# A change to a kernel

A Trainium2 kernel in Tile. Each change is traced through the code before it is run; then its result is given, and at the end why.

## The inputs

From the reference program:

~~~python
kernel_name = 'mk_seq_postln_d2_jaxref_r8_34c032'
~~~

The reference program's inputs, by name, type and shape:

~~~text
L0_attn_hidden_states: float32 [2, 512, 512]
L0_attn_Wq: float32 [4096, 512]
L0_attn_bq: float32 [4096]
L0_attn_Wk: float32 [1024, 512]
L0_attn_bk: float32 [1024]
L0_attn_Wv: float32 [1024, 512]
L0_attn_bv: float32 [1024]
L0_attn_Wo: float32 [512, 4096]
L0_attn_M: float32 [8, 128, 128]
L0_attn_z: float32 [8, 128]
L0_ffn_w_gate: float32 [1376, 512]
L0_ffn_w_up: float32 [1376, 512]
L0_ffn_w_down: float32 [512, 1376]
L1_attn_Wqkv: float32 [512, 384]
L1_attn_bqkv: float32 [384]
L1_attn_Wo: float32 [128, 512]
L1_attn_bo: float32 [512]
L1_ffn_w_gate: float32 [1376, 512]
L1_ffn_w_up: float32 [1376, 512]
L1_ffn_w_down: float32 [512, 1376]
~~~

## The kernel

This version passes the check below. Parts that the changes do not touch are left out, as marked.

~~~python
import math
from contextlib import ExitStack
import concourse.bass as bass
import concourse.tile as tile
from concourse import mybir
from concourse.bass import ts
from concourse.masks import make_identity
from concourse._compat import with_exitstack
F32 = mybir.dt.float32
F32R = mybir.dt.float32r
I32, I16, I8 = mybir.dt.int32, mybir.dt.int16, mybir.dt.int8
PE = mybir.EngineType.PE
AF = mybir.ActivationFunctionType
ALU = mybir.AluOpType
AX = mybir.AxisListType
PSUM = bass.MemoryType.PSUM
P = 128
B, S, HID = 2, 512, 512
NT = S // P
NK = HID // P
NH, G, D = 8, 4, 128
INTER = 1376
CHUNKS = [(i, min(P, INTER - i)) for i in range(0, INTER, P)]
GROUPS = [4, 4, 3]
LN_EPS = 1e-5
DEN_EPS = 1e-6
LAST = HID - 1
SQ = 32
LEAD = 6
LENT = 3
EARLY = 2
TOP12 = -4096
BELOW_HALF = 0.5 - 2.0**-13
@with_exitstack
def kernel_body(
    ctx: ExitStack,
    tc: tile.TileContext,
    x_in: bass.AP,
    wq_in: bass.AP,
    bq_in: bass.AP,
    wo0_in: bass.AP,
    m_in: bass.AP,
    z_in: bass.AP,
# ... lines 44 to 53 left out
):
    nc = tc.nc
    ctx.enter_context(tc.manual_schedule(engines={mybir.EngineType.Pool}))
    const = ctx.enter_context(tc.tile_pool(name="const", bufs=1))
    wffn = ctx.enter_context(tc.tile_pool(name="wffn", bufs=1))
    xp = ctx.enter_context(tc.tile_pool(name="xp", bufs=8))
    xtp = ctx.enter_context(tc.tile_pool(name="xtp", bufs=2))
    small = ctx.enter_context(tc.tile_pool(name="small", bufs=4))
    ps = ctx.enter_context(tc.tile_pool(name="ps", bufs=8, space=PSUM))
    ident = const.tile([P, P], F32, tag="ident", name="ident")
    ones = const.tile([P, P], F32, tag="ones", name="ones")
    wqkv = const.tile([P, NK, 3 * D], F32, tag="wqkv", name="wqkv")
    bv = const.tile([P, D], F32, tag="bv", name="bv")
    wo1 = const.tile([D, HID], F32, tag="wo1", name="wo1")
    bo = const.tile([P, HID], F32, tag="bo", name="bo")
    fill = const.tile([P, 16], F32, tag="fill", name="fill")
    nc.gpsimd.memset(fill[0:1, 0:1], 0.0)
    def psum(name):
        return ps.tile([P, 512], F32, tag="mm", name=name)
    xs = [[], []]
    def load_x(b, tiles=range(NT)):
        for t in tiles:
            x = xp.tile([P, HID], F32, tag="x", name=f"x_{b}_{t}")
            eng = nc.scalar if b == 0 and t == 1 else nc.sync
            eng.dma_start(x, x_in[b, ts(t, P), :])
            xs[b].append(x)
    load_x(0, range(2))
    bq = const.tile([D, NH], F32, tag="bq", name="bq")
    z = const.tile([D, NH], F32, tag="z", name="z")
    nc.vector.memset(ones, 1.0)
    make_identity(nc, ident)
    ln_eps = const.tile([P, 1], F32, tag="ln_eps", name="ln_eps")
    nc.vector.memset(ln_eps, LN_EPS)
    minus_half = const.tile([P, 1], F32, tag="minus_half", name="minus_half")
    nc.vector.memset(minus_half, -0.5)
    den_eps = const.tile([P, 1], F32, tag="den_eps", name="den_eps")
    nc.vector.memset(den_eps, DEN_EPS)
    below_half = const.tile([P, 1], F32, tag="below_half", name="below_half")
    nc.vector.memset(below_half, -BELOW_HALF)
    rise = psum("rise")
    for _ in range(8):
        nc.tensor.matmul(rise[:, :P], ones, ones, start=True, stop=True)
    copies = []
    def transposed(rows, name, in_turn=False):
        xt = xtp.tile([P, NK, S], F32, tag="xt", name=f"xt_{name}")
# ... lines 99 to 110 left out
    def layernorm_stats(row, name):
        st = small.tile([P, 6], F32, tag="st", name=f"st_{name}")
        taken[name] = nc.vector.bn_stats(st, row)
        mv = small.tile([P, 2], F32, tag="mv", name=f"mv_{name}", bufs=8)
        nc.vector.bn_aggr(mv, st)
        return root(mv, name)
    def root(mv, name):
        rstd = small.tile([P, 1], F32, tag="rstd", name=f"rstd_{name}", bufs=8)
        nc.gpsimd.tensor_tensor(rstd, mv[:, 1:2], ln_eps, ALU.add)
        nc.gpsimd.tensor_tensor(rstd, rstd, minus_half, ALU.pow)
        return mv, rstd
    def layernorm_apply(out, row, stats):
        mv, rstd = stats
        nc.vector.tensor_scalar(
            out, row, mv[:, 0:1], rstd, ALU.subtract, ALU.mult
        )
    def cut_to_12(y):
        yi = y.bitcast(I32)
        nc.vector.tensor_single_scalar(yi, yi, TOP12, ALU.bitwise_and)
    cut_off = {}
    def truncated_parts(pool, y, n, name):
        a = pool.tile([P, S], I8, tag="tr_a", name=f"ta_{name}")
        b = pool.tile([P, S], I16, tag="tr_b", name=f"tb_{name}")
        nc.scalar.activation(a[:n], y, AF.Relu, bias=below_half[:n])
        cut_off[name] = nc.scalar.activation(
            b[:n], y, AF.Relu, bias=below_half[:n], scale=-1.0
        )
        return a, b
    def largest(blocks, name):
        k = len(blocks)
        mx = small.tile([P, k], F32, tag=f"mx{k}", name=f"mx_{name}", bufs=1)
        for i, w in enumerate(blocks):
            nc.vector.reduce_max(mx[:, i : i + 1], w, AX.X)
        return mx
    def over_partitions(mx, name):
        k = mx.shape[-1]
        pm = psum(f"pmx_{name}")
        nc.tensor.transpose(pm[:k, :P], mx, ident)
        top = small.tile([k, 1], F32, tag=f"top{k}", name=f"top_{name}", bufs=1)
        nc.vector.reduce_max(top, pm[:k, :P], AX.X)
        dg = small.tile([k, k], F32, tag=f"dg{k}", name=f"dg_{name}", bufs=1)
        nc.vector.tensor_scalar_mul(dg, ident[:k, :k], top)
        return dg
    def scales(dg, name):
        k = dg.shape[-1]
        pb = psum(f"pbc_{name}")
        nc.tensor.matmul(pb[:, :k], ones[:k, :], dg, start=True, stop=True)
        sc = const.tile([P, k], F32, tag=f"sc_{name}", name=f"sc_{name}")
        nc.vector.tensor_scalar(sc, pb[:, :k], 1e-30, 3e38, ALU.max, ALU.min)
        inv = const.tile([P, k], F32, tag=f"inv_{name}", name=f"inv_{name}")
        nc.vector.reciprocal(inv, sc)
        return sc, inv
    def compare(junk, t, w, sc, count):
        nc.vector.scalar_tensor_tensor(
            junk, t, sc, w, ALU.mult, ALU.not_equal, accum_out=count
        )
    def total(counts, name):
        tot = small.tile([P, 1], F32, tag="tot", name=f"tot_{name}", bufs=1)
        nc.vector.reduce_sum(tot, counts, AX.X)
        return tot
    def verdict(tot, sc, name):
        k = sc.shape[-1]
        pf = psum(f"pf_{name}")
        nc.tensor.matmul(pf[:, :1], ones, tot, start=True, stop=True)
        yes = small.tile([P, 1], F32, tag="yes", name=f"yes_{name}", bufs=1)
        nc.vector.tensor_scalar(yes, pf[:, :1], 0.0, None, ALU.is_equal)
        no = small.tile([P, 1], F32, tag="no", name=f"no_{name}", bufs=1)
        nc.vector.tensor_scalar(no, pf[:, :1], 0.0, None, ALU.not_equal)
        both = const.tile([P, k + 1], F32, tag=f"eff_{name}", name=f"eff_{name}")
        flag = both[0:1, k : k + 1].bitcast(I32)
        nc.vector.tensor_copy(flag, yes[0:1, 0:1])
        eff = both[:, :k]
        nc.vector.tensor_scalar(eff, sc, yes, no, ALU.mult, ALU.add)
        return flag, eff
    def branch(flag):
        return nc.values_load(flag[0:1, 0:1], engines=[PE], min_val=0, max_val=1)
    def up_weights(gu_in, name, chunks=range(len(CHUNKS))):
        gus = []
        for c in chunks:
            i, n = CHUNKS[c]
            gu = wffn.tile([P, 2, NK, n], F32, tag=f"gu{c}", name=f"gu{name}_{c}")
            at = 2 * HID * i
            nc.sync.dma_start(
                gu.rearrange("p a k i -> p (a k i)"),
                gu_in[at : at + 2 * HID * n].rearrange("(p f) -> p f", p=P),
            )
            gus.append(gu)
        return gus
    def down_weights(wd_in, name):
        wds = []
        for c, (i, n) in enumerate(CHUNKS):
            wd = wdp.tile([P, HID], F32, tag=f"wd{c}", name=f"wd{name}_{c}")
            nc.sync.dma_start(wd[:n], wd_in[i : i + n, :])
            if n < P:
                nc.gpsimd.memset(wd[n:], 0.0)
            wds.append(wd)
        return wds
    def split(b, xt=None):
        hi = xtp.tile([P, NK, S], F32, tag="xt", name=f"xh_{b}").bitcast(F32R)
        los = [pair_tile(f"xl_{b}_{i}").bitcast(F32R) for i in range(2)]
        his = [hi[:, k, :] for k in range(NK)]
        los = [los[k // 2][:, k % 2, :] for k in range(NK)]
        def block(k):
            h, l = his[k], los[k]
            if xt is None:
                rows = psum(f"pt_f0{b}_{k}")
                for t in range(NT):
                    nc.tensor.transpose(rows[:, ts(t, P)], xs[b][t][:, ts(k, P)], ident)
            else:
                rows = xt[:, :, k, :]
                h, l = (u.rearrange("p (t q) -> p t q", t=NT) for u in (h, l))
            return (
                nc.scalar.copy(h, rows),
                nc.vector.tensor_sub(l, rows, h.bitcast(F32)),
            )
        return his + los, block
    def move_squares(squares, xt):
        src = squares.rearrange("p t (k i) -> p (t k) i", k=NK)
        dst = xt.rearrange("p t k i -> p (t k) i")
        for i in range(P // SQ):
            for j in range(P // SQ):
                eng = nc.gpsimd if i == j else nc.scalar if i == (j + 2) % 4 > 0 else nc.sync
                dma = eng.dma_start(dst[ts(j, SQ), :, ts(i, SQ)], src[ts(i, SQ), :, ts(j, SQ)])
                if eng is nc.sync:
                    last = dma
        return last
    wop = ctx.enter_context(tc.tile_pool(name="wop", bufs=6))
    def pair_tile(name):
        return wop.tile([P, 2, HID], F32, tag="wo", name=name)
    BIG = 4096.0
    UPPER = 1.0 - 2.0**-13
    def units(tile):
        return [tile[:, i, :] for i in range(tile.shape[1])]
    def exact_weights(w, parts):
        g, l, d = parts
        nc.scalar.activation(g, w, AF.Copy, scale=UPPER / BIG)
        nc.vector.scalar_tensor_tensor(l, g.bitcast(F32), -BIG, w, ALU.mult, ALU.add)
        nc.vector.tensor_sub(d, l.bitcast(F32), g.bitcast(F32))
    def upper_lower(src, h, m):
        return (
            nc.scalar.activation(h, src, AF.Copy, scale=UPPER),
            nc.vector.tensor_sub(m, src, h.bitcast(F32)),
        )
    def crossed(d, h, m):
        return nc.vector.scalar_tensor_tensor(
            d, m.bitcast(F32), -BIG, h.bitcast(F32), ALU.mult, ALU.add
        )
    def raise_main(p):
        return nc.scalar.activation(p, p, AF.Copy, scale=BIG + 1.0)
    wqp = ctx.enter_context(tc.tile_pool(name="wqp", bufs=4))
    def query_tile(name):
        return wqp.tile([P, 2, HID], F32, tag="wq", name=name)
    def ternary(eng, out, w, factor):
        if eng is nc.scalar:
            eng.activation(out, w, AF.Copy, scale=factor)
        else:
            eng.tensor_scalar(out, w, factor, None, ALU.mult)
    PAIRED = (LEAD - 2, LEAD - 1, len(CHUNKS) - 1)
    ts_up = {}
    def divided(c, a):
        n = CHUNKS[c][1]
        if c not in ts_up:
            t = (pair_tile if c in PAIRED else query_tile)(f"tu_{c}").bitcast(F32R)
            ts_up[c] = t.rearrange("p a (k i) -> p a k i", k=NK)
            if n < P:
                nc.gpsimd.memset(ts_up[c][:, :, :, n:].bitcast(F32), 0.0)
        t = ts_up[c][:, a, :, :n]
        ternary(nc.scalar, t, gus[c][:, a], inv_up[:, a : a + 1])
        return t
    n_first = 2 * LEAD
    counts = const.tile([P, 2 * len(CHUNKS)], F32, tag="counts", name="counts")
    counts_up = counts[:, :n_first], counts[:, n_first:]
    def compare_up(pool, c, a, t):
        n = CHUNKS[c][1]
        junk = pool.tile([P, NK, P], I8, tag="junk", name=f"junk_{c}_{a}", bufs=1)
        i = 2 * c + a
        compare(
            junk[:, :, :n], t.bitcast(F32), gus[c][:, a], sc_up[:, a : a + 1],
            counts[:, i : i + 1],
        )
    with tc.tile_pool(name="a0w", bufs=1) as a0w, tc.tile_pool(name="a0", bufs=2) as a0:
        wq = []
        for h in range(NH):
            if h % 2 == 0:
                two = query_tile(f"wq{h}").rearrange("p a (k d) -> p a k d", k=NK)
            w = two[:, h % 2]
            nc.sync.dma_start(w, wq_in[h])
            wq.append(w)
            if h == 0:
                load_x(0, range(2, NT))
            elif h == 1:
                nc.sync.dma_start(bq, bq_in)
                nc.sync.dma_start(z, z_in)
            elif h == 2:
                load_x(1)
        m = a0w.tile([D, NH, D], F32, tag="m", name="m")
        nc.sync.dma_start(m, m_in)
        wos = []
        for h in range(NH):
            halves = []
            if h == 6:
                gus = up_weights(gu0_in, "0", range(EARLY))
            for j in range(2):
                w = pair_tile(f"wo{h}_{j}")
                nc.sync.dma_start(w, wo0_in[h, :, ts(j, G // 2), :])
                halves.append(w)
            wos.append(halves)
        bqk = const.tile([D, 3], F32, tag="bqk", name="bqk")
        def late_loads():
            gus.extend(up_weights(gu0_in, "0", range(EARLY, len(CHUNKS))))
            nc.sync.dma_start(wqkv, wqkv_in.rearrange("(k p) f -> p k f", p=P))
            nc.sync.dma_start(bqk, bqk_in)
            nc.sync.dma_start(bv, bv_in.to_broadcast([P, D]))
            nc.sync.dma_start(wo1, wo1_in)
            nc.sync.dma_start(bo, bo_in.to_broadcast([P, HID]))
        hosts = [
            u
            for c in range(EARLY, len(CHUNKS))
            for u in units(
                wffn.tile(
                    [P, 2 * CHUNKS[c][1] // P, 512], F32R, tag=f"gu{c}", name=f"host_{c}"
                )
            )
        ]
        def host(n):
            got = hosts[:n]
            del hosts[:n]
            return got
        def single(tag, n, bufs):
            return [
                a0.tile([P, HID], F32R, tag=tag, name=f"host_{tag}{i}", bufs=bufs)
                for i in range(n)
            ]
        even = single("y", 3, 3)
        odd = single("t", 2, 2) + host(1)
        extra = single("wos", 3, 4)
        rooms_q = {1: even, 2: odd, 3: extra, 0: even, 4: odd, 5: even, 6: odd, 7: even}
        high0 = xtp.tile([P, NK, S], F32R, tag="xt", name="xh_a00")
        low0 = xtp.tile([P, NK, S], F32R, tag="xt", name="xl_a00")
        rows3 = [(units(high0), units(low0), host(NK)), tuple(host(NK) for _ in range(3))]
        raw = a0w.tile([P, NK, S], F32, tag="mw", name="xt_raw")
        lows = []
        def first_rows(t):
            pt = psum(f"pt_a00_{t}")
            for k in range(NK):
                done = nc.tensor.transpose(pt[:, ts(k, P)], xs[0][t][:, ts(k, P)], ident)
            pt = pt.rearrange("p (k t) -> p k t", k=NK)
            nc.scalar.copy(raw[:, :2, ts(t, P)], pt[:, :2])
            nc.vector.tensor_copy(raw[:, 2:, ts(t, P)], pt[:, 2:])
            lows.append(upper_lower(pt, high0[:, :, ts(t, P)], low0[:, :, ts(t, P)]))
            return done
        def first_queries():
            pq = psum("pq_0_0")
            done = first_rows(0)
            for t in range(NT):
                if t + 1 < NT:
                    with tc.issue_after(done.ins):
                        done = first_rows(t + 1)
                for k in range(NK):
                    with ExitStack() as tied:
                        if k == 0:
                            tied.enter_context(tc.issue_after(done.ins))
                        done = nc.tensor.matmul(
                            pq[:, ts(t, P)], wq[0][:, k, :], raw[:, k, ts(t, P)],
                            start=(k == 0), stop=(k == NK - 1),
                        )
            return pq
        def later_rows(k):
            pt = psum(f"pt_a01_{k}")
            for t in range(NT):
                nc.tensor.transpose(pt[:, ts(t, P)], xs[1][t][:, ts(k, P)], ident)
            h, m, d = (part[k] for part in rows3[1])
            upper_lower(pt, h, m)
            crossed(d, h, m)
        wq3 = {}
        def query_weights(h, behind=()):
            wq3[h] = rooms_q[h]
            with ExitStack() as tied:
                for step in behind:
                    tied.enter_context(tc.issue_after(step.ins))
                exact_weights(wq[h].rearrange("p k d -> p (k d)"), wq3[h])
        def passes(p, b, h, kinds, start):
            todo = [(wq3[h][i][:, ts(k, D)], rows3[b][i][k]) for i in kinds for k in range(NK)]
            for i, (w, x) in enumerate(todo):
                done = nc.tensor.matmul(
                    p, w, x, start=(start and i == 0), stop=(i == len(todo) - 1),
                    skip_group_check=not start,
                )
            return done
        def main_queries(b, h):
            pq = psum(f"pq_{b}_{h}")
            passes(pq, b, h, (0, 1), True)
            raise_main(pq)
            return b, h, pq
        def cross_queries(b, h, pq):
            if (b, h) != (0, 0):
                passes(pq, b, h, (2,), False)
            e = a0.tile([D, S], F32, tag="e", name=f"e_{b}_{h}")
            nc.scalar.activation(e, pq, AF.Exp, bias=bq[:, h : h + 1])
            r = a0.tile([D, S], F32, tag="r", name=f"r_{b}_{h}")
            nc.scalar.activation(r, pq, AF.Relu, bias=bq[:, h : h + 1])
            q = a0.tile([D, S], F32, tag="q", name=f"q_{b}_{h}", bufs=16)
            nc.vector.scalar_tensor_tensor(q, e, 1.0, r, ALU.min, ALU.add)
            qs[b][h] = q
        def turn_memory():
            for i in range(2):
                pt = psum(f"pt_m_{i}")
                for j in range(4):
                    nc.tensor.transpose(pt[:, ts(j, P)], m[:, 4 * i + j, :], ident)
                nc.scalar.copy(m[:, 4 * i : 4 * i + 4, :].rearrange("d h e -> d (h e)"), pt)
        def sum_weights(eng, h):
            w, w1 = wos[h]
            eng.tensor_add(w, w, w1)
            s = a0.tile([D, HID], F32, tag="wos", name=f"wos{h}", bufs=4)
            eng.tensor_add(s, w[:, 0, :], w[:, 1, :])
            wos[h] = s
        def fold(h):
            p = psum(f"pmw_{h}")
            nc.tensor.matmul(p, m[:, h, :], wos[h], start=True, stop=True)
            c = small.tile([P, 1], F32, tag="col", name=f"col_{h}", bufs=2)
            nc.scalar.mul(c, p[:, LAST:], -1.0)
            nc.scalar.activation(mw[:, h, :LAST], p[:, :LAST], AF.Identity, bias=c)
        def read(b, t, between):
            x = xs[b][t]
            ys, steps = [], []
            for h0 in range(0, NH, 4):
                four = []
                den = small.tile([P, 4], F32, tag="den", name=f"den_{b}_{t}_{h0}")
                for j in range(4):
                    po = psum(f"po0_{b}_{t}_{h0 + j}")
                    nc.tensor.matmul(
                        po, qs[b][h0 + j][:, ts(t, P)], mw[:, h0 + j, :],
                        start=True, stop=True,
                    )
                    nc.scalar.activation(
                        den[:, j : j + 1], po[:, LAST:], AF.Identity, bias=den_eps
                    )
                    four.append(po)
                nc.vector.reciprocal(den, den)
                for j in range(4):
                    d = den[:, j : j + 1]
                    if h0 + j < LENT:
                        y = a0.tile([P, HID], F32, tag="y", name=f"y_{b}_{t}_{j}", bufs=3)
                        nc.scalar.activation(
                            y[:, :LAST], four[j][:, :LAST], AF.Copy, scale=d
                        )
                        if ys:
                            nc.gpsimd.tensor_add(
                                ys[0][:, :LAST], ys[0][:, :LAST], y[:, :LAST]
                            )
                        ys.append(y)
                    else:
                        steps.append(nc.vector.scalar_tensor_tensor(
                            x[:, :LAST], four[j][:, :LAST], d, x[:, :LAST], ALU.mult, ALU.add
                        ))
            between(steps)
            if (b, t) == order[-1]:
                steps.append(nc.vector.tensor_add(x[:, :LAST], x[:, :LAST], ys[0][:, :LAST]))
            else:
                nc.gpsimd.tensor_add(x[:, :LAST], x[:, :LAST], ys[0][:, :LAST])
            return steps
        def check_up(c, a):
            n = CHUNKS[c][1]
            if c < LEAD:
                t = divided(c, a)
            else:
                t = a0.tile([P, NK * P], F32R, tag="t", name=f"t_{c}_{a}")
                t = t[:, : NK * n].rearrange("p (k i) -> p k i", k=NK)
                ternary(nc.scalar, t, gus[c][:, a], inv_up[:, a : a + 1])
            compare_up(a0, c, a, t)
        qs = [{}, {}]
        pq = first_queries()
        mw = a0w.tile([D, NH, HID], F32, tag="mw", name="mw")
        nc.gpsimd.tensor_copy(mw[:, :, LAST], z)
        query_weights(1, lows[1])
        items = [(0, 1), (0, 2), (0, 3), (1, 1), (1, 2), (1, 3), (1, 0)]
        items += [(b, h) for h in range(NH // 2, NH) for b in range(B)]
        held = (0, 0, pq)
        checks = [(c, a) for c in range(EARLY) for a in range(2)]
        for i, (b, h) in enumerate(items):
            begun = main_queries(b, h)
# ... lines 492 to 499 left out
            if i < 2:
                for k in range(2):
                    later_rows(2 * i + k)
            if i + 2 < len(items) and items[i + 2][1] not in wq3:
                query_weights(items[i + 2][1], [*lows[3], *made] if i == 0 else ())
            if i == 4:
                sum_weights(nc.gpsimd, 0)
                turn_memory()
                sum_weights(nc.vector, 1)
            elif i == 6:
                sum_weights(nc.vector, 2)
                sum_weights(nc.gpsimd, 3)
            elif i == 8:
                sum_weights(nc.vector, 4)
                sum_weights(nc.gpsimd, 5)
                fold(0)
                fold(1)
                mx_up = largest(
                    [gus[0][:, a].rearrange("p k i -> p (k i)") for a in range(2)], "up"
                )
            elif i == 9:
                top_up = over_partitions(mx_up, "up")
                fold(2)
            elif i == 10:
                sc_up, inv_up = scales(top_up, "up")
                fold(3)
                sum_weights(nc.vector, 6)
                sum_weights(nc.gpsimd, 7)
            elif i == 11:
                fold(4)
            elif i == 12:
                fold(5)
            elif i == 13:
                fold(6)
            if i > len(items) - 3:
                for _ in range(2):
                    check_up(*checks.pop(0))
        fold(7)
        cross_queries(*held)
        late_loads()
        order = [(b, t) for b in range(B) for t in range(NT)]
        checks += [(c, a) for c in range(EARLY, len(CHUNKS)) for a in range(2)]
        def norm_a0(i, steps):
            b, t = order[i]
            with tc.issue_after(steps[1].ins):
                stats = layernorm_stats(xs[b][t], f"a0{b}_{t}")
            with tc.issue_after(steps[-1].ins):
                mv, rstd = stats
                off = small.tile([P, 1], F32, tag="off", name=f"off_{i}")
                nc.vector.tensor_scalar(off, mv[:, 0:1], rstd, -1.0, ALU.mult, ALU.mult)
            nc.scalar.activation(xs[b][t], xs[b][t], AF.Identity, bias=off, scale=rstd)
        x2 = []
        def turn_squares(i):
            b, t = order[i]
            nc.vector.transpose(squares[:, t, :], xs[b][t])
        for i, (b, t) in enumerate(order):
            steps = read(b, t, lambda steps: norm_a0(i - 1, steps) if i else None)
            for _ in range((1, 2, 2, 3, 3, 2, 3, 2)[i]):
                check_up(*checks.pop(0))
            if i == 5:
                tot_up = total(counts_up[0], "up")
            elif i == 6:
                flag_up, eff_up = verdict(tot_up, sc_up, "up")
            if i == 5:
                parts, block = split(0)
                x2.append(parts)
                squares = xtp.tile([P, NT, HID], F32, tag="xt", name="squares")
# ... lines 567 to 573 left out
    fp = ctx.enter_context(tc.tile_pool(name="fp", bufs=2))
    def inter_tiles(name, dtype=F32):
        return [
            [
                fp.tile([P, n, S], dtype, tag=f"it{b}{g}", name=f"it_{name}{b}{g}", bufs=1)
                for g, n in enumerate(GROUPS)
            ]
            for b in range(B)
        ]
    xt1 = fp.tile([P, NT, NK, P], F32, tag="it11", name="xt_f01", bufs=1)
    moved = move_squares(squares, xt1)
    wdp = ctx.enter_context(tc.tile_pool(name="wdp", bufs=1))
    with tc.issue_after(moved.ins):
        wds = down_weights(wd0_in, "0")
    with tc.tile_pool(name="f0", bufs=2) as f0:
        factors = {}
        def decide(i, flag, eff):
            silu_scale = const.tile([P, 1], F32, tag=f"silu_scale{i}", name=f"silu_scale{i}")
            nc.vector.tensor_scalar(silu_scale, eff[:, 0:1], 1.0 / 128.0, None, ALU.mult)
            factors[i] = branch(flag), eff, silu_scale
        decide(0, flag_up, eff_up)
        inter = [[], []]
        its = inter_tiles("f0", F32R)
        for b in range(B):
            nc.gpsimd.memset(its[b][2][CHUNKS[-1][1] :, 2, :].bitcast(F32), 0.0)
        def up(b, c, behind=()):
            n = CHUNKS[c][1]
            t = ts_up[c]
            ternary_up, eff_up, silu_scale = factors[c >= LEAD]
            pp = [psum(f"pg_f0{b}_{c}"), psum(f"pu_f0{b}_{c}")]
            with tc.If(ternary_up > 0) as way:
                for a in range(2):
                    for i in range(2 * NK):
                        nc.tensor.matmul(
                            pp[a], t[:, a, i % NK, :], x2[b][i],
                            start=(i == 0), stop=(i == 2 * NK - 1),
                        )
            with way.Else():
                for a in range(2):
                    for i in range(2 * NK):
                        nc.tensor.matmul(
                            pp[a][:n], gus[c][:, a, i % NK, :],
                            x2[b][i].bitcast(F32),
                            start=(i == 0), stop=(i == 2 * NK - 1),
                        )
            sg = fp.tile([P, S], F32, tag="sg", name=f"sg_f0{b}_{c}")
            with ExitStack() as tied:
                for step in behind:
                    tied.enter_context(tc.issue_after(step.ins))
                nc.scalar.activation(sg[:n], pp[0][:n], AF.Silu, scale=silu_scale[:n])
                y = f0.tile([P, S], F32, tag="y", name=f"y_f0{b}_{c}")
                step = nc.vector.scalar_tensor_tensor(
                    y[:n], sg[:n], eff_up[:n, 1:2], pp[1][:n], ALU.mult, ALU.mult
                )
            cut_to_12(y[:n])
            ta, tb = truncated_parts(f0, y[:n], n, f"f0{b}_{c}")
            it = its[b][c // 4][:, c % 4]
            nc.vector.scalar_tensor_tensor(
                it[:n], tb[:n], 128.0, ta[:n], ALU.min, ALU.subtract
            )
            inter[b].append(it)
            for part in to_divide.get((b, c), ()):
                divided(*part)
            return step
# ... lines 638 to 640 left out
        counts_d = const.tile([P, len(CHUNKS)], F32, tag="counts_d", name="counts_d")
        nc.gpsimd.memset(counts_d, 0.0)
        td = []
        def check_down(c):
            if c % 2 == 0:
                pair = wffn.tile([P, 2, NK, P], F32, tag=f"gu{c // 2}", name=f"td_{c}")
                td.extend(pair[:, a].rearrange("p k i -> p (k i)") for a in range(2))
            ternary(nc.gpsimd, td[c].bitcast(F32R), wds[c], inv_d)
            junk = f0.tile([P, HID], I8, tag="tr_a", name=f"junk_d{c}")
            compare(junk, td[c], wds[c], sc_d, counts_d[:, c : c + 1])
        def down(b, t):
            pd = psum(f"pd_f0{b}_{t}")
            last = len(CHUNKS) - 1
            with tc.If(ternary_d > 0) as way:
                for c in range(len(CHUNKS)):
                    nc.tensor.matmul(
                        pd, inter[b][c][:, ts(t, P)], td[c].bitcast(F32R),
                        start=(c == 0), stop=(c == last),
                    )
            with way.Else():
                for c in range(len(CHUNKS)):
                    nc.tensor.matmul(
                        pd, inter[b][c][:, ts(t, P)].bitcast(F32), wds[c],
                        start=(c == 0), stop=(c == last),
                    )
            return pd
        pds, ys, stats, scaling = {}, {}, {}, {}
        def scaled(i):
            y = f0.tile([P, HID], F32, tag="y", name=f"yd_{i}")
            scaling[i] = nc.scalar.activation(y, pds[i], AF.Copy, scale=down_scale)
            cut_to_12(y)
            ys[i] = y
        def added(i, behind=(), late=()):
            b, t = order[i]
            with ExitStack() as tied:
                for step in behind:
                    tied.enter_context(tc.issue_after(step.ins))
                ta, tb = truncated_parts(f0, ys[i], P, f"d{i}")
            x = xs[b][t]
            nc.vector.scalar_tensor_tensor(x, tb, 128.0, x, ALU.min, ALU.subtract)
            with ExitStack() as tied:
                for step in late:
                    tied.enter_context(tc.issue_after(step.ins))
                taken[i] = nc.vector.scalar_tensor_tensor(x, x, -1.0, ta, ALU.mult, ALU.add)
            stats[i] = layernorm_stats(x, f"f0_{i}")
        def f0_down(i):
            if i < len(order):
                pds[i] = down(*order[i])
                scaled(i)
            if 0 <= i - 1 < len(order):
                added(i - 1)
            if 0 <= i - 2 < len(order):
                normed(i - 2)
        def normed(i):
            b, t = order[i]
            n = min(i + 1, len(order) - 1)
            with tc.issue_after(taken[n if t == NT - 1 else f"f0_{n}"].ins):
                layernorm_apply(xs[b][t], xs[b][t], stats[i])
        tot_up = total(counts_up[1], "up2")
        for c in range(LEAD - 2):
            up(0, c, [cut_off[f"f00_{c - 2}"]] if c > 1 else ())
            if c == 2:
                decide(1, *verdict(tot_up, sc_up, "up2"))
        parts, block = split(1, xt1)
        x2.append(parts)
        moved = [ins for k in range(NK) for ins in block(k)]
        for c in range(LEAD - 2, LEAD):
            up(0, c, moved)
        step = up(1, 0)
        with tc.issue_after(step.ins):
            mx_d = largest([wds[0]], "down")
        up(1, 1)
        last = len(CHUNKS) - 1
        for c in range(LEAD, last + 1):
            up(0, c)
            if c == LEAD:
                top_d = over_partitions(mx_d, "down")
            up(1, c - LEAD + 2)
            if c == LEAD:
                sc_d, inv_d = scales(top_d, "down")
            for i in range(2 * (c - LEAD), 2 * (c - LEAD) + 2):
                check_down(i)
        check_down(last)
        for c in range(last - LEAD + 3, last - 1):
            up(1, c)
        tot_d = total(counts_d, "down")
        flag_d, eff_d = verdict(tot_d, sc_d, "down")
        down_scale = const.tile([P, 1], F32, tag="down_scale", name="down_scale")
        nc.vector.tensor_scalar(down_scale, eff_d, -128.0, None, ALU.mult)
        up(1, last - 1)
        ternary_d = branch(flag_d)
        for i in range(2):
            f0_down(i)
        up(1, last, scaling.values())
        for i in range(2, len(order) - 2):
            f0_down(i)
# ... lines 737 to 746 left out
    def joined_weights(gu_in, c):
        i, n = CHUNKS[c]
        own = wffn.tile([P, 2 * NK * n], F32, tag=f"gu{c}", name=f"gu1_{c}")
        full, half = own[:, : NK * P], own[:, NK * P :]
        gate, up = (
            gu_in[2 * HID * i : 2 * HID * (i + n)]
            .rearrange("(p a k i) -> a p k i", p=P, a=2, k=NK)[a]
            for a in range(2)
        )
        first = full.rearrange("p (k i) -> p k i", k=NK)
        nc.sync.dma_start(first[:, :, :n], gate)
        nc.sync.dma_start(first[:, :, n:], up[:, :, P // 2 :])
        nc.sync.dma_start(half.rearrange("p (k i) -> p k i", k=NK), up[:, :, : P // 2])
        return full, half
    gus = up_weights(gu1_in, "1", range(6, len(CHUNKS) - 1))
    gus.append(joined_weights(gu1_in, len(CHUNKS) - 1))
    wds = down_weights(wd1_in, "1")
    gus = up_weights(gu1_in, "1", range(6)) + gus
    MAIN, CROSS = 1.0 + 1.0 / BIG, 1.0 / BIG
    cutp = ctx.enter_context(tc.tile_pool(name="cutp", bufs=2))
    def upper(h, src):
        return nc.scalar.activation(h, src, AF.Copy, scale=UPPER)
    def weight_upper(w, h, name):
        upper(h, w)
        big = cutp.tile([P, 512], F32, tag="big", name=f"big_{name}")
        nc.scalar.activation(big, w, AF.Copy, scale=BIG)
        return big
    def weight_parts(w, parts, name, big=None):
        h, l, d = parts
        if big is None:
            big = weight_upper(w, h, name)
        nc.vector.scalar_tensor_tensor(l, h.bitcast(F32), -BIG, big, ALU.mult, ALU.add)
        return nc.vector.tensor_sub(d, l.bitcast(F32), h.bitcast(F32))
    def row_parts(src, parts):
        h, l, d = parts
        upper(h, src)
        nc.vector.tensor_sub(l, src, h.bitcast(F32))
        return nc.vector.scalar_tensor_tensor(
            d, l.bitcast(F32), -BIG, h.bitcast(F32), ALU.mult, ALU.add
        )
    turn = [6, 7, 8, 9, 10, 0, 1, 2, 3, 4, 5]
    last = len(turn) - 1
    free = []
    up_parts = {}
    def take(n):
        got = free[:n]
        del free[:n]
        return got
    def split_up(j, room, bigs=(None, None)):
# ... lines 796 to 810 left out
        own = wffn.tile([P, 2 * n // P, 512], F32R, tag=f"gu{c}", name=f"ugu_{c}")
# ... lines 812 to 817 left out
    def table(func, behind):
        with tc.issue_after(behind.ins):
            warm = small.tile([1, 1], F32, tag="warm", name=f"warm_{func.name}", bufs=1)
            nc.scalar.activation(warm, ln_eps[0:1], func)
# ... lines 822 to 864 left out
    def scores(b):
        qt, kt, _ = qkv[b]
        got = []
        for t in range(NT):
            p = psum(f"psc_{b}_{t}")
            nc.tensor.matmul(p, qt[:, ts(t, P)], kt, start=True, stop=True)
            got.append((p, small.tile([P, 1], F32, tag="mx", name=f"mx_{b}_{t}", bufs=8)))
        def maxima(tiles):
            for t in tiles:
                p, mx = got[t]
                nc.vector.reduce_max(mx, p, AX.X)
                done = nc.vector.tensor_scalar_mul(mx, mx, -scale)
            return done
        return got, maxima
    def exponentials(b, got, behind={}):
        sums = small.tile([P, NT], F32, tag="sums", name=f"sums_{b}")
# ... lines 881 to 899 left out
    for b in range(B):
        for t in range(NT):
            nc.gpsimd.tensor_add(xs[b][t], xs[b][t], bo)
    pt0 = transposed(probs[0][0], "p0")
    with tc.issue_after(copies[-3].ins):
        scaled_max = maxima([NT - 1])
    moved = exponentials(1, got1, {1: copies[-4], 2: copies[-2]})
    table(AF.Silu, moved)
    with tc.issue_after(scaled_max.ins):
        done = split_up(2, room2, bigs2)
    with tc.issue_after(done.ins):
        for _, sums in probs:
            nc.vector.reciprocal(sums, sums)
    ots = []
    ot2 = query_tile("ot")
    def values(b, pt, cuts):
        ot = ot2[:, b, :]
        w = S // cuts
        for i in range(cuts):
            po = psum(f"pot_{b}_{i}")
            for k in range(NT):
                nc.tensor.matmul(
                    po[:, :w], qkv[b][2][:, k, :], pt[:, k, ts(i, w)],
                    start=(k == 0), stop=(k == NT - 1),
                )
            (nc.vector.tensor_copy if b else nc.scalar.copy)(ot[:, ts(i, w)], po[:, :w])
        ots.append(ot)
    def scalar_norm(x, stats, name):
        mv, rstd = stats
        off = small.tile([P, 1], F32, tag="off", name=f"off1_{name}")
        nc.gpsimd.tensor_scalar(off, mv[:, 0:1], rstd, -1.0, ALU.mult, ALU.mult)
        nc.scalar.activation(x, x, AF.Identity, bias=off, scale=rstd)
    def output(b, t):
        p = psum(f"po1_{b}_{t}")
        nc.tensor.matmul(p, ots[b][:, ts(t, P)], wo1, start=True, stop=True)
        return p
    def attended(b, t, p):
        x = xs[b][t]
        nc.vector.scalar_tensor_tensor(
            x, p, probs[b][1][:, t : t + 1], x, ALU.mult, ALU.add
        )
    def norm_a1(b, t):
        x = xs[b][t]
        scalar_norm(x, layernorm_stats(x, f"a1{b}_{t}"), f"a1{b}_{t}")
    def rows_room(b, name):
        if b == 0:
            tiles = [
                wop.tile([P, 2, 512], F32R, tag="wo", name=f"{name}_{i}") for i in range(6)
            ]
        else:
            tiles = [
                xtp.tile([P, NK, S], F32R, tag="xt", name=f"{name}_{i}") for i in range(2)
            ] + [wqp.tile([P, 2, 512], F32R, tag="wq", name=f"{name}_{i}") for i in range(2, 4)]
        return [u for t in tiles for u in units(t)]
    def split_rows(b, room, behind=None):
        parts, pts = [], []
        def turn(k):
            pt = psum(f"pt_f1{b}_{k}")
            with ExitStack() as tied:
                if behind and k:
                    tied.enter_context(tc.issue_after(pts[k - 1][1].ins))
                for t in range(NT):
                    turned = nc.tensor.transpose(
                        pt[:, ts(t, P)], xs[b][t][:, ts(k, P)], ident
                    )
            pts.append((pt, turned))
        if behind:
            for k in range(NK):
                turn(k)
            with tc.issue_after(pts[-1][1].ins):
                p = behind[0]()
        for k in range(NK):
# ... lines 972 to 975 left out
            if behind and k == 0:
                with tc.issue_after(done.ins):
                    behind[1](p)
        return parts, done
    values(0, pt0, 1)
    pt1 = transposed(probs[1][0], "p1")
    for t in range(NT):
        attended(0, t, output(0, t))
        norm_a1(0, t)
    values(1, pt1, 2)
    for t in range(NT - 1):
        attended(1, t, output(1, t))
# ... lines 988 to 994 left out
    for t in range(NT):
        with tc.issue_after(done.ins):
            stats1.append(layernorm_stats(xs[1][t], f"a11_{t}"))
    for t in range(NT):
        with tc.issue_after(taken["a11_3"].ins):
            layernorm_apply(xs[1][t], xs[1][t], stats1[t])
    evicted = [fp.tile([P, S], F32, tag="sg", name=f"ev_{i}") for i in range(2)]
    for i in range(2):
        evicted += units(query_tile(f"ev_q{i}"))
    def products(b, j, a):
        h, l, d = (u.rearrange("p (k i) -> p k i", k=NK) for u in up_parts[j, a])
        pc, pm = psum(f"pc_{b}_{j}_{a}"), psum(f"pm_{b}_{j}_{a}")
        passes = [
            [(w[:, k], x3[b][k][i], (pm, pm, pc)[i]) for i, w in enumerate((h, l, d))]
            for k in range(NK)
        ]
        return pc, pm, passes
# ... lines 1012 to 1017 left out
        for _, _, p in todo:
# ... lines 1019 to 1025 left out
    def sum_up(pc, pm):
        ev = evicted.pop(0)
        evicted.append(ev)
        nc.scalar.activation(ev, pc, AF.Copy, scale=CROSS)
        nc.vector.scalar_tensor_tensor(ev, pm, MAIN, ev, ALU.mult, ALU.add)
        return ev
# ... lines 1032 to 1047 left out
    its = {}
    def up1(b, j):
        n = CHUNKS[turn[j]][1]
        g = j // 4
        if (b, g) not in its:
            its[b, g] = fp.tile(
# ... lines 1054 to 1071 left out
    def split_down():
        c = turn[len(down_parts)]
        parts = take(3)
        weight_parts(wds[c], parts, f"wd{c}")
        down_parts.append(parts)
        free.append(wdp.tile([P, 512], F32R, tag=f"wd{c}", name=f"uwd_{c}"))
    def split_tile(b, t):
        got = []
        for g, k in enumerate(GROUPS):
            room = take(3)
            src = its[b, g][:, :, ts(t, P)]
            parts = [u[:, : k * P].rearrange("p (k i) -> p k i", k=k) for u in room]
            row_parts(src, parts)
            got.append((room, parts))
        return got
    def down1(b, t, got, cuts):
        x = xs[b][t]
        w = HID // cuts
        st = small.tile([P, cuts, 6], F32, tag=f"st{cuts}", name=f"st_{b}_{t}")
# ... lines 1091 to 1109 left out
        mv = small.tile([P, 2], F32, tag="mv", name=f"mv_f1_{b}_{t}", bufs=8)
# ... lines 1111 to 1114 left out
        else:
            rstd = small.tile([P, 1], F32, tag="rstd", name=f"rstd_f1_{b}_{t}", bufs=8)
# ... lines 1117 to 1123 left out
        for room, _ in got:
            free.extend(room)
    free.extend(units(const.tile([P, 3, 512], F32R, tag="wqkv", name="u_wqkv")))
    for tag in ("wo1", "bo"):
        free.append(const.tile([P, 512], F32R, tag=tag, name=f"u_{tag}"))
# ... lines 1129 to 1133 left out
        before, moved = moved, up1(b, j)
# ... lines 1135 to 1158 left out
    for i, (b, t) in enumerate(order):
        down1(b, t, quarters[i], 2 if i == len(order) - 1 else 1)
        if i + 2 < len(order):
            quarters.append(split_tile(*order[i + 2]))
def _gate_up(gate, up):
    import numpy as np
    both = np.stack([gate, up]).reshape(2, INTER, NK, P)
    return np.concatenate(
        [both[:, i : i + n].transpose(3, 0, 2, 1).reshape(-1) for i, n in CHUNKS]
    )
def kernel(**inputs):
# ... lines 1170 to 1193 left out
    for name, a in laid.items():
        a = np.ascontiguousarray(a)
        arrays[f"in_{name}"] = a
        args.append(
            nc.dram_tensor(
# ... lines 1199 to 1201 left out
    args.append(nc.dram_tensor("out_0", (B, S, HID), F32, kind="ExternalOutput").ap())
# ... lines 1203 to 1207 left out
~~~

## The check

Each version is built for the chip and then run in the instruction-level simulator with its race detector on. The run must end, and the outputs must be finite and agree with the reference within bounds. A version can fail by a data race, a semaphore race, a deadlock, NaN or inf, wrong values, a read of memory that it has not written, or a refusal by the build. The simulator fills memory that was never written with NaN and refuses most reads of bytes that still belong to an earlier tile. Tile gives a tile its slot at its first write; tiles of one tag take their slots in the order in which the code first writes them, while other ready work may be reordered; a deadlock over slots is found when the kernel is built.

## Change 1, to the kernel above

~~~diff
--- before.py
+++ after.py
@@ -28,7 +28,7 @@
 SQ = 32
 LEAD = 6
 LENT = 3
-EARLY = 2
+EARLY = 4
 TOP12 = -4096
 BELOW_HALF = 0.5 - 2.0**-13
 @with_exitstack
@@ -234,9 +234,11 @@
                 if eng is nc.sync:
                     last = dma
         return last
-    wop = ctx.enter_context(tc.tile_pool(name="wop", bufs=6))
+    wop = ctx.enter_context(tc.tile_pool(name="wop", bufs=4))
     def pair_tile(name):
         return wop.tile([P, 2, HID], F32, tag="wo", name=name)
+    def spare_tile(name, dtype=F32):
+        return wop.tile([P, 2, HID], dtype, tag="wx", name=name, bufs=2)
     BIG = 4096.0
     UPPER = 1.0 - 2.0**-13
     def units(tile):
@@ -270,7 +272,7 @@
     def divided(c, a):
         n = CHUNKS[c][1]
         if c not in ts_up:
-            t = (pair_tile if c in PAIRED else query_tile)(f"tu_{c}").bitcast(F32R)
+            t = (spare_tile if c in PAIRED else query_tile)(f"tu_{c}").bitcast(F32R)
             ts_up[c] = t.rearrange("p a (k i) -> p a k i", k=NK)
             if n < P:
                 nc.gpsimd.memset(ts_up[c][:, :, :, n:].bitcast(F32), 0.0)
@@ -280,12 +282,11 @@
     n_first = 2 * LEAD
     counts = const.tile([P, 2 * len(CHUNKS)], F32, tag="counts", name="counts")
     counts_up = counts[:, :n_first], counts[:, n_first:]
-    def compare_up(pool, c, a, t):
+    def compare_up(c, a, t, junk):
         n = CHUNKS[c][1]
-        junk = pool.tile([P, NK, P], I8, tag="junk", name=f"junk_{c}_{a}", bufs=1)
         i = 2 * c + a
         compare(
-            junk[:, :, :n], t.bitcast(F32), gus[c][:, a], sc_up[:, a : a + 1],
+            junk[:, : NK * n].rearrange("p (k i) -> p k i", k=NK), t.bitcast(F32), gus[c][:, a], sc_up[:, a : a + 1],
             counts[:, i : i + 1],
         )
     with tc.tile_pool(name="a0w", bufs=1) as a0w, tc.tile_pool(name="a0", bufs=2) as a0:
@@ -307,14 +308,11 @@
         nc.sync.dma_start(m, m_in)
         wos = []
         for h in range(NH):
-            halves = []
-            if h == 6:
+            if h == 4:
                 gus = up_weights(gu0_in, "0", range(EARLY))
-            for j in range(2):
-                w = pair_tile(f"wo{h}_{j}")
-                nc.sync.dma_start(w, wo0_in[h, :, ts(j, G // 2), :])
-                halves.append(w)
-            wos.append(halves)
+            w = pair_tile(f"wo{h}")
+            nc.sync.dma_start(w, wo0_in[h, :, : G // 2, :])
+            wos.append(w)
         bqk = const.tile([D, 3], F32, tag="bqk", name="bqk")
         def late_loads():
             gus.extend(up_weights(gu0_in, "0", range(EARLY, len(CHUNKS))))
@@ -342,6 +340,7 @@
                 for i in range(n)
             ]
         even = single("y", 3, 3)
+        hosts[:0] = [u for i in range(2) for u in units(spare_tile(f"host_x{i}", F32R))]
         odd = single("t", 2, 2) + host(1)
         extra = single("wos", 3, 4)
         rooms_q = {1: even, 2: odd, 3: extra, 0: even, 4: odd, 5: even, 6: odd, 7: even}
@@ -405,12 +404,11 @@
         def cross_queries(b, h, pq):
             if (b, h) != (0, 0):
                 passes(pq, b, h, (2,), False)
-            e = a0.tile([D, S], F32, tag="e", name=f"e_{b}_{h}")
-            nc.scalar.activation(e, pq, AF.Exp, bias=bq[:, h : h + 1])
             r = a0.tile([D, S], F32, tag="r", name=f"r_{b}_{h}")
             nc.scalar.activation(r, pq, AF.Relu, bias=bq[:, h : h + 1])
+            nc.scalar.activation(pq, pq, AF.Exp, bias=bq[:, h : h + 1])
             q = a0.tile([D, S], F32, tag="q", name=f"q_{b}_{h}", bufs=16)
-            nc.vector.scalar_tensor_tensor(q, e, 1.0, r, ALU.min, ALU.add)
+            nc.vector.scalar_tensor_tensor(q, pq, 1.0, r, ALU.min, ALU.add)
             qs[b][h] = q
         def turn_memory():
             for i in range(2):
@@ -419,8 +417,7 @@
                     nc.tensor.transpose(pt[:, ts(j, P)], m[:, 4 * i + j, :], ident)
                 nc.scalar.copy(m[:, 4 * i : 4 * i + 4, :].rearrange("d h e -> d (h e)"), pt)
         def sum_weights(eng, h):
-            w, w1 = wos[h]
-            eng.tensor_add(w, w, w1)
+            w = wos[h]
             s = a0.tile([D, HID], F32, tag="wos", name=f"wos{h}", bufs=4)
             eng.tensor_add(s, w[:, 0, :], w[:, 1, :])
             wos[h] = s
@@ -477,11 +474,15 @@
                 t = a0.tile([P, NK * P], F32R, tag="t", name=f"t_{c}_{a}")
                 t = t[:, : NK * n].rearrange("p (k i) -> p k i", k=NK)
                 ternary(nc.scalar, t, gus[c][:, a], inv_up[:, a : a + 1])
-            compare_up(a0, c, a, t)
+            junk = a0.tile([P, NK * P], I8, tag="junk", name=f"junk_{c}_{a}", bufs=1)
+            compare_up(c, a, t, junk)
         qs = [{}, {}]
         pq = first_queries()
         mw = a0w.tile([D, NH, HID], F32, tag="mw", name="mw")
-        nc.gpsimd.tensor_copy(mw[:, :, LAST], z)
+        for h in range(NH):
+            nc.gpsimd.dma_start(wos[h], wo0_in[h, :, G // 2 :, :], accum_op=ALU.add)
+            if h == 0:
+                nc.gpsimd.tensor_copy(mw[:, :, LAST], z)
         query_weights(1, lows[1])
         items = [(0, 1), (0, 2), (0, 3), (1, 1), (1, 2), (1, 3), (1, 0)]
         items += [(b, h) for h in range(NH // 2, NH) for b in range(B)]
@@ -503,35 +504,20 @@
             if i + 2 < len(items) and items[i + 2][1] not in wq3:
                 query_weights(items[i + 2][1], [*lows[3], *made] if i == 0 else ())
             if i == 4:
-                sum_weights(nc.gpsimd, 0)
                 turn_memory()
-                sum_weights(nc.vector, 1)
-            elif i == 6:
-                sum_weights(nc.vector, 2)
-                sum_weights(nc.gpsimd, 3)
-            elif i == 8:
-                sum_weights(nc.vector, 4)
-                sum_weights(nc.gpsimd, 5)
-                fold(0)
-                fold(1)
+            if 4 <= i < 12:
+                sum_weights(nc.vector, i - 4)
+            if 6 <= i < 13:
+                fold(i - 6)
+            if i == 7:
                 mx_up = largest(
                     [gus[0][:, a].rearrange("p k i -> p (k i)") for a in range(2)], "up"
                 )
+            elif i == 8:
+                top_up = over_partitions(mx_up, "up")
             elif i == 9:
-                top_up = over_partitions(mx_up, "up")
-                fold(2)
-            elif i == 10:
                 sc_up, inv_up = scales(top_up, "up")
-                fold(3)
-                sum_weights(nc.vector, 6)
-                sum_weights(nc.gpsimd, 7)
-            elif i == 11:
-                fold(4)
-            elif i == 12:
-                fold(5)
-            elif i == 13:
-                fold(6)
-            if i > len(items) - 3:
+            elif 10 <= i < 14:
                 for _ in range(2):
                     check_up(*checks.pop(0))
         fold(7)
@@ -554,7 +540,7 @@
             nc.vector.transpose(squares[:, t, :], xs[b][t])
         for i, (b, t) in enumerate(order):
             steps = read(b, t, lambda steps: norm_a0(i - 1, steps) if i else None)
-            for _ in range((1, 2, 2, 3, 3, 2, 3, 2)[i]):
+            for _ in range((0, 1, 1, 1, 1, 1, 1, 1)[i]):
                 check_up(*checks.pop(0))
             if i == 5:
                 tot_up = total(counts_up[0], "up")
@@ -696,26 +682,39 @@
             n = min(i + 1, len(order) - 1)
             with tc.issue_after(taken[n if t == NT - 1 else f"f0_{n}"].ins):
                 layernorm_apply(xs[b][t], xs[b][t], stats[i])
-        tot_up = total(counts_up[1], "up2")
+        def check_late():
+            c, a = checks.pop(0)
+            n = CHUNKS[c][1]
+            t = its[1][2][:, len(checks) % 2, : NK * n].rearrange("p (k i) -> p k i", k=NK)
+            with tc.issue_after(list(cut_off.values())[-1].ins):
+                ternary(nc.scalar, t, gus[c][:, a], inv_up[:, a : a + 1])
+            compare_up(c, a, t, f0.tile([P, S], I8, tag="tr_a", name=f"junk_{c}_{a}"))
         for c in range(LEAD - 2):
             up(0, c, [cut_off[f"f00_{c - 2}"]] if c > 1 else ())
-            if c == 2:
-                decide(1, *verdict(tot_up, sc_up, "up2"))
+            if c:
+                check_late()
         parts, block = split(1, xt1)
         x2.append(parts)
         moved = [ins for k in range(NK) for ins in block(k)]
         for c in range(LEAD - 2, LEAD):
             up(0, c, moved)
-        step = up(1, 0)
+            check_late()
+        for c in range(2):
+            step = up(1, c)
+            check_late()
+        tot_up = total(counts_up[1], "up2")
+        verdict_up = verdict(tot_up, sc_up, "up2")
         with tc.issue_after(step.ins):
             mx_d = largest([wds[0]], "down")
-        up(1, 1)
+        up(1, 2)
+        decide(1, *verdict_up)
         last = len(CHUNKS) - 1
         for c in range(LEAD, last + 1):
             up(0, c)
             if c == LEAD:
                 top_d = over_partitions(mx_d, "down")
-            up(1, c - LEAD + 2)
+            if c < last:
+                up(1, c - LEAD + 3)
             if c == LEAD:
                 sc_d, inv_d = scales(top_d, "down")
             for i in range(2 * (c - LEAD), 2 * (c - LEAD) + 2):
@@ -944,8 +943,8 @@
     def rows_room(b, name):
         if b == 0:
             tiles = [
-                wop.tile([P, 2, 512], F32R, tag="wo", name=f"{name}_{i}") for i in range(6)
-            ]
+                wop.tile([P, 2, 512], F32R, tag="wo", name=f"{name}_{i}") for i in range(4)
+            ] + [spare_tile(f"{name}_{i}", F32R) for i in range(4, 6)]
         else:
             tiles = [
                 xtp.tile([P, NK, S], F32R, tag="xt", name=f"{name}_{i}") for i in range(2)
~~~

### Trace

1. Hunks, in order.
   - `EARLY` goes from 2 to 4: load split, `hosts`, `checks`.
   - Tag `wo` goes from 6 to 4 slots; new tag `wx` gets 2.
   - `divided`: chunks 4, 5, 10 move to `wx`.
   - `compare_up` takes `junk` from its caller.
   - `wo0_in` loads become one tile per head holding the first half; `gus` loads at `h == 4`.
   - `hosts` gains four units of `wx`.
   - `cross_queries`: `e` is removed and Exp is written in place into PSUM `pq`.
   - `sum_weights` has one add.
   - `check_up` makes `junk` in `a0`.
   - Eight Pool DMAs with `accum_op=ALU.add`.
   - Sums, folds, scale and checks are moved in the item loop.
   - Check counts per row tile change.
   - `check_late` uses `its[1][2]`; the verdict and the `up(1, c)` calls move.
   - `rows_room(0)` becomes 4 `wo` and 2 `wx`.

2. Host count. Chunks 4 to 9 give 2 units each, chunk 10 gives `2 * 96 // 128 = 1`, total 13; `wx` adds 4, total 17. Use: `host(1)`, then `host(NK)` = 4, then three times 4 = 12; total 17. `even` takes no host, so inserting after it alters nothing. `hosts[:0] =` mutates the list that `host` closes over. The units are F32R, 512 wide, as needed.

3. Do the early loads clash with the hosts? Chunks 0 to 3 load into `gu0`..`gu3`; hosts begin at `range(EARLY, ...)`, so `gu4`. `late_loads` extends `gus` from 4 after `cross_queries(*held)`, when the hosts' users have all been written in code. Indices of `gus` stay 0..10.

4. `wo` slots. wo0..wo3 fill four slots; wo4 needs wo0 released, which happens after `sum_weights(nc.vector, 0)` at i = 4. wo7 needs wo3 released, at i = 7. The early `gus` loads precede wo4 on the queue, so they do not sit behind it. `x`, `bq`, `z`, `m` come earlier still.

5. Can Pool, kept in written order, lock up? Its order is DMA 0, the copy into `mw`, DMAs 1..7. DMA 0 needs wo0 only. The copy needs `raw` released (same tag `mw`), after `first_queries`, written before. DMA 4 needs wo4, thus sum 0 on VectorE, which needs DMA 0, earlier on Pool. DMA 7 needs sum 3, which needs DMA 3. The former Pool sums are gone, and the printed work up to i = 7 needs no later Pool result. Lines 492 to 499 are left out; no claim rests on them. The chain always points backwards.

6. Accumulate legality and arithmetic. The Trainium skill says that per-element accumulate belongs to SWDGE, issued from GpSimd; these are. It also warns that other access to the destination must be separated by the earlier DMA's semaphore: load wo[h], accumulate and `sum_weights` touch the same tile, so Tile's dependencies put waits between them. Eight DMAs hit eight tiles, no bytes shared in flight. Shape: `wo0_in[h, :, G // 2 :, :]` is [128, 2, 512], equal to the tile. Result: w0 = g0+g2, w1 = g1+g3, then added, the same grouping as the removed add.

7. Tag `wos`, four slots. `extra` holds three. Sum 0 at i = 4 takes the fourth. Sum 1 at i = 5 needs a free one: `extra[0]` and `extra[1]` are last read by `main_queries(1, 3)`, called at the head of i = 5. Sum 2 at i = 6 takes the next. Sum 3 at i = 7 can use wos0's, released by `fold(0)` at i = 6. Middle trip i = 9: sum 5, fold 3. Last: i = 11 sum 7, i = 12 fold 6; `fold(7)` follows the loop. Each fold comes at least two trips after its sum, and `turn_memory` runs at i = 4.

8. Scale chain. i = 7 `mx_up`, i = 8 `top_up`, i = 9 `inv_up`, i = 10..13 checks two at a time: eight, exactly `range(4)` by 2. tu_0..tu_3 take `wq` slots: pair 0/1 is read last by `query_weights(0)` at i = 4, pair 4/5 by `query_weights(5)` at i = 7, pair 6/7 by `query_weights(7)` at i = 11; tu_3 is written at i = 13. Order holds.

9. Exp in place. `r` reads `pq` first, then Exp overwrites it on the same engine; Tile tracks both. The VectorE op reads `pq` in PSUM and `r` in SBUF: one PSUM input, which is allowed. The write is fp32, ScalarE to PSUM, legal. `q` is still min(exp, 1) + relu.

10. `wx` slots. host_x0 and host_x1 are last read in cross passes ended by `cross_queries(*held)`. tu_4 first writes at the row loop's second trip, tu_5 at the fourth. tu_10 needs tu_4 released, after `up(1, 4)`. That call moves from loop c = 8 to c = 7, still before `up(0, 10)`. The contents of `to_divide` are left out; every moved `up(1, c)` up to 6 only comes earlier relative to `up(0, c)` with c ≥ 7.

11. Check tally. `checks` gets 14; the row loop pops 0+7 = 7: (4,0) to (7,0). `total(counts_up[0])` at i = 5 needs columns 0..11; five are popped by then, the four of chunks 4 and 5 included. `check_late` pops 7: three in the first loop (c = 1, 2, 3), two, two; ends with (10,1). `total(counts_up[1])` follows all of them, so no column is NaN.

12. `check_late` storage. `its[1][2]` is [128, 3, 512] F32R; indices run 0,1,0,1,0,1,0, width 512 or 384. Zeroed rows 96.. lie in index 2, untouched. Real values arrive at `up(1, 8)` and `up(1, 9)`, full 128 rows, after. `xt1` uses `it11`, a different tag. The junk of 512 bytes matches `tr_a`. `cut_off` is non-empty: the first call follows `up(0, 1)`, and the tie is ScalarE to ScalarE.

13. `up` coverage for b = 1: 0, 1, 2, then 3..6 at c = 6..9 (none at 10), 7, 8, 9, 10; each once, in order, so `inter[1]` indexes hold. `factors[1]` is set before `up(0, 6)`. `td` pair c//2 overwrites gu0 at c = 6 after `up(1, 0)`, gu3 at c = 9 after `up(1, 3)`, gu4 at c = 10 after `up(1, 4)`.

14. Later slots and space. xl_0_* and xl_1_* fill the four `wo` slots after all sums. `rows_room(0)` gets 4 + 2 tiles, twelve units as before. Bytes of `wop` stay at six 4 KiB tiles; `e` frees 4 KiB. Whether a left-out line takes more than four `wo` tiles at once cannot be seen.

15. Weighing: no printed line yields a fault. The riskiest access is the accumulating DMA into wo4..wo7 behind recycled slots; it closes with `sum_weights(nc.vector, i - 4)`, which frees each slot on an engine that needs only earlier Pool DMAs. Remaining doubt is a slot cycle through hidden lines. The forecast is that the version passes.

Verdict before the run: it passes the check (chance of passing: 77 in 100).

### Result

The version passed the check.

## Why change 1 passed

A near version read memory that it had not written, or went out of bounds:

~~~text
RuntimeError: Attempt to read data for sbuf tensor counts_117 (id: 21) accessed memory that's partially uninitialized
~~~

From that version to this one:

~~~diff
--- before.py
+++ after.py
@@ -541,5 +541,5 @@
         for i, (b, t) in enumerate(order):
             steps = read(b, t, lambda steps: norm_a0(i - 1, steps) if i else None)
-            for _ in range((0, 1, 1, 1, 1, 1, 1, 0)[i]):
+            for _ in range((0, 1, 1, 1, 1, 1, 1, 1)[i]):
                 check_up(*checks.pop(0))
             if i == 5:
~~~

The place most easily broken is the tally of `checks`. The code decides it: every column of `counts` is written only by one `compare_up`, at `i = 2 * c + a`, and no memset covers the tile. After the item loop has popped the first eight, fourteen pairs remain, (4,0) to (10,1). `(0, 1, 1, 1, 1, 1, 1, 1)[i]` pops seven, up to (7,0). `check_late` runs three, two and two times: seven more, up to (10,1). Only then does `total(counts_up[1], "up2")` read columns 12 to 21, all written.

The near version ends that tuple in 0. The row loop then pops six, `check_late` takes seven, and (10,1) stays in the list. Column 2 * 10 + 1 = 21 is never written. The message names `counts_117` as "partially uninitialized", which fits one missing column; the reading instruction is not named, but is likely the `reduce_sum` of `total(counts_up[1], "up2")`. The "(id: 21)" is not shown to be a column number. `counts_up[0]` was safe in both versions: five pops by i = 5 cover columns 8 to 12, and the item loop covers 0 to 7.

The trace in hindsight. Step 11 decided it: seven pops in the row loop, seven in `check_late`, ending at (10,1), "so no column is NaN". That is the same count the near version misses by one. The pass settles the doubt of steps 14 and 15 about a slot cycle through hidden lines, as far as the build goes, and step 5's Pool order. Steps 5, 10 and 14 touched left-out lines (492 to 499, `to_divide`, later `wo` tiles) and said so. The ordering of the accumulating DMAs on a chip was not run.

To carry over. When a change redistributes pops from one work list over several loops, add up the pops and match them to the list before the first read of the results, column by column, where no memset covers the tile.
